# Cross-attention, gated expert block, DTW alignment, and a second expert block

A Trainium2 kernel in raw Bass, and a series of changes to it. Each change is traced through the code, then its result is given.

The kernel programs the five queues directly: the sync queue issues the DMAs printed here, the tensor engine fills eight PSUM banks with transposes and products, the scalar and vector engines evacuate and transform them, and gpsimd works on data in SBUF. It runs a latent cross-attention, a 16-expert gated block, a dynamic-time-warping alignment with a row scan and a backtrack, and an 8-expert GELU block. Products that need more precision split each fp32 operand into an F32R high part and a residue and add three products in one PSUM group. F32R operands such as `sel0`, `combT`, `be2_hi` and `be2_lo` lie over fp32 `_words` tensors of the same bytes, which gpsimd zeroes, in the case of `sel0` fills, and copies in place. Counted semaphores give all the ordering between engines: producers attach increments to their instructions and consumers wait for counts.

## The inputs

The reference program's inputs, by name, type and shape:

~~~text
x: float32 [4, 512, 128]
ctx_1024: float32 [4, 77, 128]
g_xattn: float32 [2]
g_ffn: float32 [2]
L0_xattn_ln_l_w: float32 [128]
L0_xattn_ln_l_b: float32 [128]
L0_xattn_ln_c_w: float32 [128]
L0_xattn_ln_c_b: float32 [128]
L0_xattn_Wq: float32 [128, 1024]
L0_xattn_Wkv: float32 [128, 2048]
L0_xattn_Wo: float32 [1024, 128]
L0_xattn_bo: float32 [128]
L0_ffn_gate_w: float32 [16, 128]
L0_ffn_gate_b: float32 [16]
L0_ffn_We1: float32 [16, 128, 64]
L0_ffn_be1: float32 [16, 64]
L0_ffn_We2: float32 [16, 64, 128]
L0_ffn_be2: float32 [16, 128]
L0_ffn_We3: float32 [16, 128, 64]
L0_ffn_be3: float32 [16, 64]
L0_ffn_ws1: float32 [128, 128]
L0_ffn_bs1: float32 [128]
L0_ffn_ws2: float32 [128, 128]
L0_ffn_bs2: float32 [128]
L0_ffn_ws3: float32 [128, 128]
L0_ffn_bs3: float32 [128]
L1_ffn_Wg: float32 [128, 8]
L1_ffn_alpha: float32 [8]
L1_ffn_ln_w: float32 [8, 128]
L1_ffn_ln_b: float32 [8, 128]
L1_ffn_fc1_w: float32 [8, 128, 512]
L1_ffn_fc1_b: float32 [8, 512]
L1_ffn_fc2_w: float32 [8, 512, 128]
L1_ffn_fc2_b: float32 [8, 128]
~~~

## The kernel

This version passes the check below. Parts that the changes do not touch are left out, as marked.

~~~python
from contextlib import ExitStack
import concourse.bass as bass
from concourse import mybir
ALU = mybir.AluOpType
ACT = mybir.ActivationFunctionType
AX = mybir.AxisListType
F32 = mybir.dt.float32
U32 = mybir.dt.uint32
F32R = mybir.dt.float32r
P = 128
B, N, D = 4, 512, 128
S = 77
W = 16
C = N // W
H, DH = 16, 64
HS = H * S
E0, F0 = 16, 64
E1, F1 = 8, 512
EPS = 1e-5
BIG = 1e30
KC = [128] * (HS // 128) + [HS % 128]
SCORE_HEADS = [6, 5, 5]
STEPS = S + C - 1
ROWW = W + 1
PADROWS = S + 2 * (C - 1)
E_HI, E_LO = 59874.14171519782, 1.670170079024566e-05
CHOICE = [(0, 27), (27, 54), (54, 81), (81, STEPS)]
R_COMB0, R_EXP1, R_L1 = 22, 6, 12
LO = 32
NROWS = 80
I_COLS, I_CT, I_CLT, I_WQ, I_K, I_V, I_A, I_BT, I_B = 0, 1, 2, 3, 5, 13, 21, 37, 53
N_PREP = I_B + 3 * B
BY_ACT = [n < I_A or n % 2 == 0 for n in range(N_PREP)]
def emptied(n):
    acts = sum(BY_ACT[:n + 1])
    return acts, n + 1 - acts
COL = {"ln_l_w": 0, "ln_l_b": 1, "ln_c_w": 2, "ln_c_b": 3, "bo": 4, "bs1": 5, "bs2": 6, "bs3": 7,
       "be1": 8, "be3": 16, "ln_w": 24, "ln_b": 32, "fc2_b": 40, "fc1_b": 48}
def build(nc, a, out, stage=9):
    ctx = ExitStack()
    with ctx:
        at = {}
        def sb(name, shape, dt=F32):
            at[name] = (nc.sbuf_base + 31) // 32 * 32
            return ctx.enter_context(nc.sbuf_tensor(name, shape, dt))
        def part(name, region, words, shape):
            return nc.alloc_sbuf_tensor_at(name, shape, F32R, offset=at[region] + 4 * words)
        def sem(name):
            return ctx.enter_context(nc.semaphore(name))
        X = sb("X", [P, W, D])
        Y = sb("Y", [P, W, D])
# ... lines 52 to 84 left out
        A = sb("A", [P, B, HS])
        R3 = sb("R3", [P, B * HS])
        BT = R3[:, :].rearrange("p (b n) -> p b n", b=B)
        Et = BT
        Bc = sb("Bc", [P, B, len(KC), D])
        Bs = sb("Bs", [P, len(KC), D])
        R4 = sb("R4", [P, len(KC) * N])
        PT = R4[:, :].rearrange("p (k n) -> p k n", k=len(KC))
        latb = sb("latb", [P, B, P])
        sums = sb("sums", [P, 2, H])
        we1 = sb("we1", [P, E0, F0])
        we3 = sb("we3", [P, E0, F0])
        we2 = sb("we2", [P, E0 // 2, D])
        be2 = sb("be2", [E0, D])
        ws1 = sb("ws1", [P, D])
        ws2 = sb("ws2", [P, D])
        ws3 = sb("ws3", [P, D])
        R4o = [0]
        def r4(shape_free, dt=F32, parts=P):
            n = 1
            for q in shape_free:
                n *= q
            words = n if dt == F32 or dt == U32 else (n + 1) // 2
            v = R4[0:parts, R4o[0]:R4o[0] + words]
            R4o[0] += words
            if dt != F32:
# ... lines 111 to 129 left out
        def rounded(name, shape):
            return sb(name + "_words", shape), part(name, name + "_words", 0, shape)
# ... lines 132 to 136 left out
        Av = A[:, :, :].rearrange("p b n -> p (b n)")
        def slots(region, lo, n):
            return region[:, lo:lo + n * N].rearrange("p (s n) -> p s n", s=n)
        silu = slots(Av, 0, 3)
# ... lines 141 to 165 left out
        def r3(*shape_free, parts=P):
            n = 1
            for q in shape_free:
                n *= q
            v = R3[0:parts, R3o[0]:R3o[0] + n]
            R3o[0] += n
            if len(shape_free) > 1:
                names = " ".join(f"a{k}" for k in range(len(shape_free)))
                v = v.rearrange(f"p ({names}) -> p {names}", **{f"a{k}": q for k, q in enumerate(shape_free)})
            return v
# ... lines 176 to 185 left out
        V = R4[:, STEPS * W:2 * STEPS * W].rearrange("p (t w) -> p t w", w=W)
# ... lines 187 to 200 left out
        PS = ctx.enter_context(nc.psum_tensor("PS", [P, 8, 512], F32))
        def bank(k, n=512, parts=P, lo=0):
            return PS[0:parts, k, lo:lo + n]
        Dscr = nc.dram_tensor("Dscr", [P, PADROWS * ROWW], F32, kind="Internal").ap()
        Vscr = nc.dram_tensor("Vscr", [P, STEPS * W], F32, kind="Internal").ap()
# ... lines 206 to 239 left out
        N_ROWS_DMA = len(COL)
        N_SMALL = 6
        N_CONSTS = 1 + 4 * B + 3
        COST_BANKS = [(0, 6), (6, 12), (12, 16)]
        B_GROUPS = [range(0, 4), range(4, 8), range(8, 10)]
        COMB_BANKS = [2, 5, 6, 7]
        LN_CTX, LN_LAT, LN_E0, LN_DTW, LN_G1, LN_E1 = range(6)
        def ln_wait(eng, k, w=W - 1):
            eng.wait_ge(ln_dve, B + W // 2 * (k - 1) + w // 2 + 1)
            if w > 0:
                eng.wait_ge(ln_act, W // 2 * (k - 1) + (w + 1) // 2)
# ... lines 251 to 254 left out
        def prep_out(n, copy):
            k = 2 + n % 4
            if n == I_COLS:
                copy(cols[:, 0:NROWS], bank(k, NROWS))
                return copy(cols[:, NROWS:NROWS + E0], bank(k, E0, lo=NROWS))
            if n == I_CT:
                return copy(cT[:, :, :], bank(k, B * S).rearrange("p (b s) -> p b s", b=B))
            if n < I_K:
                return copy(wqT[:, 512 * (n - I_WQ):512 * (n - I_WQ) + 512], bank(k))
            if n < I_V:
                return copy(kT[:, n - I_K, :], bank(k, B * S))
            if n < I_A:
                return copy(vT[:, n - I_V, :], bank(k, B * S))
            if n < I_B:
                dst, h = (A, n - I_A) if n < I_BT else (BT, n - I_BT)
                return copy(dst[:, :, S * h:S * h + S], bank(k, B * S).rearrange("p (b s) -> p b s", b=B))
            b, g = (n - I_B) // 3, (n - I_B) % 3
            src = PS[:, k, :].rearrange("p (k d) -> p k d", k=4)
            if g < 2:
                return copy(Bc[:, b, 4 * g:4 * g + 4, :], src)
            copy(Bc[:, b, 8, :], src[:, 0, :])
            return copy(Bc[0:KC[9], b, 9, :], src[0:KC[9], 1, :])
        @block.sync
        def _(sp):
            sp.dma_start(cn[:, :, :], a["ctx_1024"].rearrange("b s d -> s b d")).then_inc(in_ctx, 16)
            for name, src, n in (("ln_l_w", "L0_xattn_ln_l_w", 0), ("ln_l_b", "L0_xattn_ln_l_b", 0),
                                 ("ln_c_w", "L0_xattn_ln_c_w", 0), ("ln_c_b", "L0_xattn_ln_c_b", 0),
# ... lines 282 to 286 left out
                if n == 0:
                    v = v.rearrange("(o d) -> o d", o=1)
                elif name in ("be1", "be3"):
                    v = v.rearrange("(q e) i -> q (e i)", e=2)
                elif name == "fc1_b":
                    v = v.rearrange("e (f i) -> (e f) i", i=P)
                sp.dma_start(rows[COL[name]:COL[name] + max(n, 1), :], v).then_inc(in_rows, 16)
            sp.dma_start(gate_rows[:, :], a["L0_ffn_gate_w"]).then_inc(in_small, 16)
            sp.dma_start(wq, a["L0_xattn_Wq"]).then_inc(in_wq, 16)
            sp.dma_start(we1[:, :, :], a["L0_ffn_We1"].rearrange("e d i -> d e i")).then_inc(in_e0, 16)
            sp.dma_start(we3[:, :, :], a["L0_ffn_We3"].rearrange("e d i -> d e i")).then_inc(in_e0, 16)
            sp.dma_start(we2[:, :, :], a["L0_ffn_We2"].rearrange("(q e) i d -> (e i) q d", e=2)).then_inc(in_e0, 16)
            sp.dma_start(be2[:, :], a["L0_ffn_be2"]).then_inc(in_e0, 16)
            sp.dma_start(ws1[:, :], a["L0_ffn_ws1"]).then_inc(in_e0, 16)
            sp.dma_start(ws2[:, :], a["L0_ffn_ws2"]).then_inc(in_e0, 16)
            sp.dma_start(ws3[:, :], a["L0_ffn_ws3"]).then_inc(in_e0, 16)
            sp.wait_ge(prep_done, N_PREP)
            sp.dma_start(fc1, a["L1_ffn_fc1_w"].rearrange("e d f -> d e f")).then_inc(in_fc1, 16)
            sp.dma_start(fc2, a["L1_ffn_fc2_w"].rearrange("e (f i) d -> i e f d", i=P)).then_inc(in_fc2, 16)
            sp.wait_ge(dtw_init, 1)
            sp.dma_start(Dscr[:, 0:(C - 1) * ROWW], bigrow).then_inc(d_stored, 16)
            sp.dma_start(Dscr[:, (C - 1 + S) * ROWW:PADROWS * ROWW], bigrow).then_inc(d_stored, 16)
            sp.wait_ge(cost_sqrt, 1)
            sp.dma_start(Dscr[:, (C - 1) * ROWW:(C - 1 + S) * ROWW],
                         Dt.rearrange("p t w -> p (t w)")).then_inc(d_stored, 16)
            sp.wait_ge(d_stored, 48)
            sp.dma_start(Dsk.rearrange("p t w -> p (t w)"), Dskew).then_inc(d_loaded, 16)
            for n, (lo, hi) in enumerate(CHOICE):
                sp.wait_ge(choice, n + 1)
                sp.dma_start(Vscr[:, lo * W:hi * W], V[:, lo:hi, :].rearrange("p t w -> p (t w)")).then_inc(v_stored, 16)
            sp.wait_ge(v_stored, 16 * len(CHOICE))
            sp.dma_start(Vn_flat, Vskew).then_inc(v_loaded, 16)
            for g in range(4):
                sp.wait_ge(t_evac, 4 * T_OUT + g + 1)
                sp.dma_start(ov[:, 4 * g:4 * g + 4, :], X[:, 4 * g:4 * g + 4, :]).then_inc(stored, 16)
            sp.wait_ge(stored, 64)
        @block.gpsimd
        def _(g):
# ... lines 325 to 331 left out
            g.memset(block_last[:, :], 0.0).then_inc(const0, 1)
            g.memset(sel0_words[:, :, :], 0.0).then_inc(const0, 1)
            g.memset(sel1_words[:, :, :], 0.0).then_inc(const0, 1)
            g.memset(low[:, :, :], 1.0).then_inc(const0, 1)
            g.memset(Bc[:, :, len(KC) - 1, :], 0.0).then_inc(const0, 1)
            g.memset(combT_words[:, :], 0.0).then_inc(const0, 1)
            g.memset(be2_hi_words[:, :], 0.0).then_inc(const0, 1)
            g.memset(be2_lo_words[:, :], 0.0).then_inc(const0, 1)
            g.wait_ge(const0, 12)
            for b in range(B):
# ... lines 342 to 357 left out
            g.iota(iota_e[:, :], pattern=[[1, E0]], base=0, channel_multiplier=0,
                   allow_small_or_imprecise_dtypes=True).then_inc(consts, 1)
            g.affine_select(out=low[:, :, :], in_=low[:, :, :], compare_op=ALU.is_gt, fill=0.0, base=0,
                            pattern=[[1, 4], [-1, 4]], channel_multiplier=0).then_inc(consts, 1)
            for k in range(2):
                v = sel0_words[:, :, :].rearrange("k q (e i) -> k q e i", e=2)
                if k:
                    g.wait_ge(sel_ready, 2)
                g.affine_select(out=v, in_=v, compare_op=ALU.not_equal, fill=1.0, base=-LO * k,
                                pattern=[[-2, E0 // 2], [-1, 2], [0, F0]], channel_multiplier=1).then_inc(sel_ready, 1)
                g.affine_select(out=sel1_words[:, :, :], in_=sel1_words[:, :, :], compare_op=ALU.not_equal, fill=1.0,
                                base=-LO * k, pattern=[[-1, E1], [0, P]], channel_multiplier=1).then_inc(sel_ready, 1)
            g.wait_ge(sel_ready, 4)
            for words, as_f32r in ((sel0_words, sel0), (sel1_words, sel1)):
                g.tensor_copy(as_f32r[:, :, :], words[:, :, :]).then_inc(sel_ready, 1)
            for words, as_f32r in ((combT_words, combT), (be2_hi_words, be2_hi), (be2_lo_words, be2_lo)):
                g.tensor_copy(as_f32r[:, :], words[:, :]).then_inc(sel_ready, 1)
            def lat_copy(n, b, j):
                g.tensor_copy(latb[:, j, :].rearrange("p (w c) -> p w c", c=C),
                              T1[:, 4 * j:4 * j + 4, bass.ds(b * C, C)]).then_inc(lat_slot, 1)
            for j in range(4):
                g.wait_ge(t_evac, 4 * T_LAT + j + 1)
                lat_copy(j, 0, j)
            g.wait_ge(prep_act, emptied(N_PREP - 1)[0])
            g.wait_ge(prep_dve, emptied(N_PREP - 1)[1])
            g.tensor_copy(Bs[:, :, :], Bc[:, 0, :, :]).then_inc(b_slot, 1)
            with g.Fori(0, B - 1) as b:
                for j in range(4):
                    g.wait_ge(score_done, b * 12 + 3 * j + 3)
                    lat_copy(j, b + 1, j)
                g.wait_ge(pv_done, b + 2)
                g.tensor_copy(Bs[:, :, :], Bc[:, bass.ds(b + 1, 1), :, :].rearrange("p a k d -> p (a k) d")
                              ).then_inc(b_slot, 1)
            for n, (w, w_hi, w_lo) in enumerate(SPLIT0):
                g.wait_ge(w0_hi, n + 1)
                g.tensor_tensor(w_lo, w, w_hi.bitcast(F32), ALU.subtract).then_inc(w0_lo, 1)
            for k in range(4):
                r = slice(4 * k, 4 * k + 4)
                g.wait_ge(t_evac, 4 * T_E0 + k + 1)
                g.tensor_tensor(x0_lo[:, r, :], T1[:, r, :], x0_hi[:, r, :].bitcast(F32), ALU.subtract).then_inc(x0_lo_done, 1)
            g.wait_ge(be2_split, 1)
            g.wait_ge(sel_ready, 9)
            g.tensor_tensor(be2_lo[0:E0, :], be2[:, :], be2_hi[0:E0, :].bitcast(F32), ALU.subtract).then_inc(be2_split, 1)
            g.wait_ge(b1_done, 1)
            for e in range(E1):
                g.tensor_scalar(fc1[:, e, :], fc1[:, e, :], cols[:, COL["ln_w"] + e:COL["ln_w"] + e + 1], 1.0,
                                ALU.mult, ALU.mult).then_inc(fc1_scaled, 1)
            for n, (lo, hi) in enumerate(CHOICE):
                g.wait_ge(row_done, hi)
                r = slice(lo, hi)
                g.tensor_tensor(du[:, r, :], Rh[:, r, 1:1 + W], Rh[:, r, 0:W], ALU.subtract).then_inc(choice_pool, 1)
                g.tensor_tensor(V[:, r, :], Rh[:, lo + 1:hi + 1, 0:W], mh[:, r, 0:W], ALU.subtract).then_inc(choice_pool, 1)
                g.wait_ge(choice_pool, 5 * n + 2)
                g.tensor_scalar(du[:, r, :], du[:, r, :], 0.0, None, ALU.is_lt).then_inc(choice_pool, 1)
                g.tensor_scalar(V[:, r, :], V[:, r, :], 0.0, None, ALU.is_ge).then_inc(choice_pool, 1)
                g.wait_ge(choice_pool, 5 * n + 4)
                g.tensor_tensor(du[:, r, :], du[:, r, :], jj1[:, :].unsqueeze(1).to_broadcast([P, hi - lo, W]),
                                ALU.add).then_inc(choice_pool, 1)
                g.wait_ge(choice_pool, 5 * n + 5)
                g.tensor_tensor(V[:, r, :], V[:, r, :], du[:, r, :], ALU.mult).then_inc(choice, 1)
            for e in range(E1):
                g.wait_ge(fc_hi, e + 1)
                g.tensor_tensor(fc1_lo[:, e, :], fc1[:, e, :], fc1_hi[:, e, :].bitcast(F32), ALU.subtract).then_inc(fc_lo, 1)
            for e in range(E1):
                g.wait_ge(fc_hi, E1 + e + 1)
                g.tensor_tensor(fc2_lo[:, e, :, :], fc2[:, e, :, :], fc2_hi[:, e, :, :].bitcast(F32),
                                ALU.subtract).then_inc(fc_lo, 1)
            for k in range(4):
                r = slice(4 * k, 4 * k + 4)
                g.wait_ge(t_evac, 4 * T_E1 + k + 1)
                g.tensor_tensor(x1_lo[:, r, :], T2[:, r, :], x1_hi[:, r, :].bitcast(F32), ALU.subtract).then_inc(x1_lo_done, 1)
        @block.vector
        def _(v):
# ... lines 431 to 435 left out
            def col(name, k=0):
                return cols[:, COL[name] + k:COL[name] + k + 1]
            m = [0]
            def ln_step(ins):
                ins.then_inc(ln_math, 1)
                m[0] += 1
            def ln_so_far():
                v.wait_ge(ln_math, m[0])
# ... lines 444 to 476 left out
            def ln_apply(src, dst, ws, i=0, parts=P):
                if parts == P:
                    v.scalar_tensor_tensor(out=lnw[:, 12 if i == 0 else 5, :], in0=lnw[:, 3, :], scalar=-1.0,
                                           in1=lnw[:, 10 + i, :], op0=ALU.mult, op1=ALU.mult).then_inc(ln_shift, 1)
                for w in ws:
                    v.tensor_scalar(dst[:, w, :], src[:, w, :], lnw[0:parts, 3, w:w + 1],
                                    lnw[0:parts, 10 + i, w:w + 1], ALU.subtract, ALU.mult).then_inc(ln_dve, 1)
            ONE_NORM = [(1.0, EPS)]
            TWO_NORMS = [(1.0 + EPS, EPS * EPS)]
            EVEN = range(0, W, 2)
            def add_back(k):
                for g in range(4):
                    v.wait_ge(t_done, 4 * k + g + 1)
                    x4 = X[:, 4 * g:4 * g + 4, :]
                    v.tensor_tensor(x4, bank(g % 2).rearrange("p (w d) -> p w d", w=4), x4, ALU.add).then_inc(t_evac, 1)
            v.wait_ge(in_ctx, 16)
            ln_statistics(LN_CTX, cn[:, :, :], B, lambda w: None, ONE_NORM, S)
            ln_apply(cn[:, :, :], cln, range(B), parts=S)
            v.wait_ge(in_x, 16)
            ln_statistics(LN_LAT, X, W, lambda w: None, TWO_NORMS)
            ln_apply(X, Y, EVEN)
            v.wait_ge(prep_act, 1)
            for g in range(4):
                v.wait_ge(t_done, 4 * T_LAT + g + 1)
                v.tensor_scalar(T1[:, 4 * g:4 * g + 4, :], bank(g % 2).rearrange("p (w n) -> p w n", w=4),
                                col("ln_l_w"), col("ln_l_b"), ALU.mult, ALU.add).then_inc(t_evac, 1)
            for n in range(I_A, N_PREP):
                if not BY_ACT[n]:
                    v.wait_ge(prep_done, n + 1)
                    prep_out(n, lambda o, i: v.tensor_copy(o, i)).then_inc(prep_dve, 1)
            v.wait_ge(misc_act, 2)
            v.tensor_tensor(bs2g[:, :], col("bs2"), tg[:, 2:3], ALU.mult).then_inc(misc_dve, 1)
            def softmax(n, j):
                e = Et[:, j, :]
                eh = e.rearrange("p (h s) -> p h s", h=H)
                v.wait_ge(exp_done, 3 * n + 3)
                v.tensor_scalar(e, e, E_HI, E_LO, ALU.min, ALU.max).then_inc(softmax_step, 1)
                v.wait_ge(softmax_step, 4 * n + 1)
                v.tensor_reduce(sums[:, 0, :], eh, AX.X, ALU.add).then_inc(softmax_step, 1)
                v.wait_ge(softmax_step, 4 * n + 2)
                v.reciprocal(sums[:, 1, :], sums[:, 0, :]).then_inc(softmax_step, 1)
                v.wait_ge(softmax_step, 4 * n + 3)
                v.tensor_tensor(eh, eh, sums[:, 1, :].unsqueeze(2).to_broadcast([P, H, S]), ALU.mult
                                ).then_inc(softmax_step, 1)
            def attention(b, last):
                softmax(4 * b + 2, 2)
                softmax(4 * b + 3, 3)
                if not last:
                    softmax(4 * b + 4, 0)
                    softmax(4 * b + 5, 1)
                v.wait_ge(pv_done, b + 2)
                v.tensor_scalar(T2[:, :, bass.ds(b * C, C)], bank(6).rearrange("p (w c) -> p w c", w=W),
                                col("bo"), tg[:, 0:1], ALU.add, ALU.mult).then_inc(pv_free, 1)
            softmax(0, 0)
            softmax(1, 1)
# ... lines 532 to 538 left out
            def did(ins):
                ins.then_inc(route, 1)
                r[0] += 1
            def so_far():
                v.wait_ge(route, r[0])
            def per_token(x, n):
                return x.unsqueeze(2).to_broadcast([P, W, n])
# ... lines 546 to 560 left out
            def comb_low(layer, n):
                for g, k in enumerate(COMB_BANKS):
                    v.wait_ge(comb_hi, 4 * layer + g + 1)
                    r = slice(N * g, N * g + N)
                    v.tensor_tensor(combT[LO:LO + n, r], bank(k, parts=n), combT[0:n, r].bitcast(F32), ALU.subtract
                                    ).then_inc(comb_lo, 1)
# ... lines 567 to 618 left out
            def glu_unit(b, u):
                n = 9 * b + u
                u = u % 9
                v.wait_ge(silu0, n + 1)
                v.scalar_tensor_tensor(out=glu[:, u % 3, :], in0=bank(3 + u % 3),
                                       scalar=col("be3", u - 1) if u else col("bs3"), in1=silu[:, u % 3, :],
                                       op0=ALU.add, op1=ALU.mult).then_inc(glu0, 1)
            def block0(b, last):
                for u in range(9):
                    if u:
                        v.wait_ge(cb0, 8 * b + u)
                        v.wait_ge(glu0, 9 * b + u + 4)
                        v.tensor_tensor(glu[:, u % 3, :], glu[:, u % 3, :], bank(7), ALU.mult).then_inc(scaled0, 1)
                    if not (last and u == 8):
                        glu_unit(b, u + 1)
                    v.wait_ge(glu_hi_done, 9 * b + u + 1)
                    v.tensor_tensor(glu_lo[:, u % 3, :], glu[:, u % 3, :], glu_hi[:, u % 3, :].bitcast(F32),
                                    ALU.subtract).then_inc(glu_lo_done, 1)
            glu_unit(0, 0)
            with v.Fori(0, B - 1) as b:
# ... lines 639 to 649 left out
            v.wait_ge(sq_done, 1)
            v.tensor_reduce(bb, Y2[:, :, :], AX.X, ALU.add).then_inc(cost_step, 1)
            v.wait_ge(cost_step, 2)
            v.tensor_tensor(base, aab.unsqueeze(1).to_broadcast([P, W, S]), bb.unsqueeze(2).to_broadcast([P, W, S]),
                            ALU.add).then_inc(cost_step, 1)
            v.wait_ge(cost_step, 3)
            v.tensor_copy(Dt[:, :, W:ROWW], block_last[:, :].unsqueeze(1).to_broadcast([P, S, 1]))
            for k, (lo, hi) in enumerate(COST_BANKS):
                v.wait_ge(cost_mm, k + 1)
                v.scalar_tensor_tensor(out=Dt[:, :, lo:hi].rearrange("p i w -> p w i"),
                                       in0=bank(2 + k, (hi - lo) * S).rearrange("p (w i) -> p w i", i=S), scalar=-2.0,
                                       in1=base[:, lo:hi, :], op0=ALU.mult, op1=ALU.add).then_inc(cost_step, 1)
            v.wait_ge(cost_step, 6)
            v.tensor_scalar(Dt[:, :, 0:W], Dt[:, :, 0:W], 0.0, None, ALU.max).then_inc(cost_step, 1)
            v.wait_ge(dve_consts, 1)
            v.wait_ge(dtw_init, 1)
            v.wait_ge(d_loaded, 16)
            shift = [C - 1] + list(range(C - 1))
            for t in range(STEPS):
                if t:
                    v.wait_ge(row_done, t)
                    v.stream_shuffle(Rh[:, t + 1, 0:1], Rh[:, t, W + 1:W + 2], shift)
                v.tensor_tensor(mh[:, t, 0:W], Rh[:, t, 1:1 + W], Rh[:, t, 0:W], ALU.min).then_inc(pre_done, 1)
                v.wait_ge(pre_done, t + 1)
                v.tensor_tensor_scan(Rh[:, t + 1, 1:2 + W], mh[:, t, :], Dsk[:, t, :],
                                     Rh[:, t + 1, 0:1] if t else first[:, :], ALU.min, ALU.add).then_inc(row_done, 1)
            v.wait_ge(b1_done, 1)
            v.tensor_tensor(b1c[:, :], bank(7, 32), cols[:, COL["fc1_b"]:COL["fc1_b"] + 32], ALU.add
                            ).then_inc(b1_out, 1)
            v.wait_ge(v_loaded, 16)
            for n, i in enumerate(range(S - 1, -1, -1)):
                v.scalar_tensor_tensor(out=pick[:, :], in0=jj2[:, :], scalar=vals[:, i + 1:i + 2], in1=Vn[:, i, :],
                                       op0=ALU.is_le, op1=ALU.mult).then_inc(back, 1)
                v.wait_ge(back, 3 * n + 1)
                v.tensor_reduce(pickm[:, :], pick[:, :], AX.X, ALU.max).then_inc(back, 1)
                v.wait_ge(back, 3 * n + 2)
                v.tensor_reduce(vals[:, i:i + 1], pickm[:, :].to_broadcast([P, C]), AX.X, ALU.max,
                                apply_transpose=True).then_inc(back, 1)
                v.wait_ge(back, 3 * n + 3)
            v.wait_ge(vcol_done, 1)
# ... lines 690 to 722 left out
            def gelu_low(b, u):
                n = 32 * b + u
                v.wait_ge(gelu_hi_done, n + 1)
                v.tensor_tensor(gelu_lo[:, u % 4, :], gelu[:, u % 4, :], gelu_hi[:, u % 4, :].bitcast(F32),
                                ALU.subtract).then_inc(gelu_lo_done, 1)
            def block1(b, last):
                acc = T1[:, bass.ds(4 * b, 4), :].rearrange("p w n -> p (w n)")
                for u in range(3, 35):
# ... lines 731 to 737 left out
                    if u > 3 and step == 1:
                        v.wait_ge(cbs1, n + 1)
                        v.wait_ge(down1, 4 * n + 8)
                        v.scalar_tensor_tensor(out=yt[:, e % 2, :] if e else acc, in0=bank(4 + e % 2),
                                               scalar=col("fc2_b", e), in1=cbs[:, e % 2, :],
                                               op0=ALU.add, op1=ALU.mult).then_inc(y1_used, 1)
                    if step == 2 and e:
                        v.wait_ge(y1_used, n + 3)
                        if e > 1:
                            v.wait_ge(acc1, 7 * b + e - 1)
                        v.tensor_tensor(acc, acc, yt[:, e % 2, :], ALU.add).then_inc(acc1, 1)
            for u in range(3):
                gelu_low(0, u)
# ... lines 751 to 753 left out
            for g in range(4):
                v.wait_ge(t_done, 4 * T_OUT + g + 1)
                x4 = X[:, 4 * g:4 * g + 4, :]
                v.scalar_tensor_tensor(out=x4, in0=bank(g % 2).rearrange("p (w d) -> p w d", w=4), scalar=tg[:, 3:4],
                                       in1=x4, op0=ALU.mult, op1=ALU.add).then_inc(t_evac, 1)
        @block.scalar
        def _(s):
# ... lines 761 to 771 left out
            def col(name, k=0):
                return cols[:, COL[name] + k:COL[name] + k + 1]
            s.wait_ge(const0, 3)
            def bring(function):
                s.activation(unused[:, :], eps_col[:, :], function)
            def ln_root(k, f=1, n=W, parts=P):
                s.wait_ge(ln_var, k + 1)
                s.activation(lnw[0:parts, 8:8 + f, 0:n], lnw[0:parts, 6:6 + f, 0:n], ACT.Sqrt).then_inc(ln_sqrt, 1)
            def ln_odd(src, dst, i=0, count=None):
                s.wait_ge(ln_shift, count)
                for w in range(1, W, 2):
                    c = 12 if i == 0 else 5
                    s.activation(dst[:, w, :], src[:, w, :], ACT.Identity, bias=lnw[:, c, w:w + 1],
                                 scale=lnw[:, 10 + i, w:w + 1]).then_inc(ln_act, 1)
            bring(ACT.Sqrt)
            ln_root(LN_CTX, n=B, parts=S)
            for n in range(N_PREP):
                if BY_ACT[n]:
# ... lines 790 to 794 left out
                    else:
                        prep_out(n, lambda o, i: s.activation(o, i, ACT.Copy)).then_inc(prep_act, 1)
                if n == I_CLT:
                    ln_root(LN_LAT)
                    ln_odd(X, Y, count=1)
                    s.wait_ge(prep_act, 2)
                    s.activation(csq[:, :, :], cT[:, :, :], ACT.Square).then_inc(misc_act, 1)
            s.wait_ge(in_small, 16 * N_SMALL)
            s.activation(tg[:, :], gains[:, :], ACT.Tanh).then_inc(misc_act, 1)
            bring(ACT.Exp)
            def exps(n, jj):
                s.wait_ge(pt_done, 3 * n + 3)
                h0 = 0
                for k, nh in enumerate(SCORE_HEADS):
                    s.wait_ge(score_done, 3 * n + k + 1)
                    s.activation(Et[:, jj % 4, h0 * S:(h0 + nh) * S], bank(2 + (3 * jj + k) % 4, nh * S), ACT.Exp,
                                 scale=DH ** -0.5).then_inc(exp_done, 1)
                    h0 += nh
            def weights_out(n, b, j):
                for g in range(3):
# ... lines 815 to 819 left out
                    if g < 2:
                        s.activation(PT[:, k0:k0 + 4, P * j:P * j + P], src, ACT.Copy).then_inc(pt_free, 1)
                    else:
                        s.activation(PT[:, 8, P * j:P * j + P], src[:, 0, :], ACT.Copy)
                        s.activation(PT[0:KC[9], 9, P * j:P * j + P], src[0:KC[9], 1, :], ACT.Copy).then_inc(pt_free, 1)
            exps(0, 0)
            exps(1, 1)
            def attention(b, last):
                for j in range(4):
                    if not (last and j > 1):
                        exps(4 * b + j + 2, j + 2)
                    weights_out(4 * b + j, b, j)
            with s.Fori(0, B - 1) as b:
                attention(b, False)
            attention(B - 1, True)
            def t_copy(k, dst):
                for g in range(4):
                    s.wait_ge(t_done, 4 * k + g + 1)
                    s.activation(dst[:, 4 * g:4 * g + 4, :], bank(g % 2).rearrange("p (w n) -> p w n", w=4),
                                 ACT.Copy).then_inc(t_evac, 1)
            s.wait_ge(in_e0, 16 * 7)
            for w, w_hi, _ in SPLIT0:
                s.activation(w_hi, w, ACT.Copy).then_inc(w0_hi, 1)
            s.wait_ge(sel_ready, 9)
            s.activation(be2_hi[0:E0, :], be2[:, :], ACT.Copy).then_inc(be2_split, 1)
            bring(ACT.Sqrt)
            ln_root(LN_E0)
            ln_odd(X, Y, count=2)
            bring(ACT.Exp)
            def t_copy_split(k, full, high):
                for g in range(4):
                    s.wait_ge(t_done, 4 * k + g + 1)
                    src = bank(g % 2).rearrange("p (w n) -> p w n", w=4)
                    s.activation(full[:, 4 * g:4 * g + 4, :], src, ACT.Copy)
                    s.activation(high[:, 4 * g:4 * g + 4, :], src, ACT.Copy).then_inc(t_evac, 1)
            def comb_high(layer, n):
                for g, k in enumerate(COMB_BANKS):
                    s.wait_ge(combT_done, 4 * layer + g + 1)
                    s.activation(combT[0:n, N * g:N * g + N], bank(k, parts=n), ACT.Copy).then_inc(comb_hi, 1)
            s.wait_ge(b_slot, B)
            t_copy_split(T_E0, T1, x0_hi)
# ... lines 861 to 864 left out
            def silu_unit(b, u):
                s.wait_ge(up0, 9 * b + u + 1)
                u = u % 9
                s.activation(silu[:, u % 3, :], bank(u % 3), ACT.Silu,
                             bias=col("be1", u - 1) if u else col("bs1")).then_inc(silu0, 1)
            def glu_high(b, u):
                n = 9 * b + u
                if u % 9:
                    s.wait_ge(scaled0, 8 * b + u)
                else:
                    s.wait_ge(glu0, n + 4)
                s.wait_ge(down0, n + 1)
                s.activation(glu_hi[:, u % 3, :], glu[:, u % 3, :], ACT.Copy).then_inc(glu_hi_done, 1)
            def block0(b, last):
                for u in range(1, 9):
# ... lines 880 to 904 left out
            for e in range(E1):
                s.wait_ge(fc1_scaled, e + 1)
                s.activation(fc1_hi[:, e, :], fc1[:, e, :], ACT.Copy).then_inc(fc_hi, 1)
            s.wait_ge(in_fc2, 16)
            s.wait_ge(choice, len(CHOICE))
            for e in range(E1):
                s.activation(fc2_hi[:, e, :, :], fc2[:, e, :, :], ACT.Copy).then_inc(fc_hi, 1)
            for b in range(B):
                s.wait_ge(al_done, b + 1)
# ... lines 914 to 925 left out
            def gelu_unit(b, u):
                n = 32 * b + u
                s.wait_ge(up1, n + 1)
                s.wait_ge(gelu_lo_done, n + 1)
                s.activation(gelu[:, u % 4, :], bank(u % 4), ACT.Gelu_apprx_tanh, bias=b1c[:, u:u + 1]).then_inc(gelu1, 1)
            def gelu_high(b, u):
                n = 32 * b + u
                s.wait_ge(gelu1, n + 5)
                s.wait_ge(down1, n + 1)
                s.activation(gelu_hi[:, u % 4, :], gelu[:, u % 4, :], ACT.Copy).then_inc(gelu_hi_done, 1)
            s.wait_ge(b1_out, 1)
            with s.Fori(0, B) as b:
# ... lines 938 to 941 left out
        def _(pe):
# ... lines 943 to 946 left out
            def t_set(k, src, ready, after=None):
                for g in range(4):
                    n = 4 * k + g
                    if n > 1:
                        pe.wait_ge(t_evac, n - 1)
                    for w in range(4 * g, 4 * g + 4):
                        ready(w)
                        ins = pe.transpose(bank(g % 2, P, lo=P * (w % 4)), src[:, w, :], ident[:, :])
                    ins.then_inc(t_done, 1)
                    if after and g:
                        after(g - 1)
                if after:
                    after(3)
            def normed(k):
                return lambda w: ln_wait(pe, k, w)
            def logits(k, weights, n):
                def group(g):
                    pe.wait_ge(t_evac, 4 * k + g + 1)
                    for w in range(4 * g, 4 * g + 4):
                        ins = pe.matmul(bank(7, n, lo=n * w), T1[:, w, :], weights, start=True, stop=True)
                    if g == 3:
                        ins.then_inc(logits_done, 1)
                return group
            def transpose_comb(n):
                for g, k in enumerate(COMB_BANKS):
                    for q in range(4):
                        ins = pe.transpose(bank(k, P, n, P * q), comb[:, 4 * g + q, 0:n], ident[:, :])
                    ins.then_inc(combT_done, 1)
            def item(n):
                if n >= 4:
                    q = emptied(n - 4)
                    pe.wait_ge(prep_act if BY_ACT[n - 4] else prep_dve, q[0] if BY_ACT[n - 4] else q[1])
                return 2 + n % 4
            def have(n):
                q = emptied(n)
                pe.wait_ge(prep_act, q[0])
                if q[1]:
                    pe.wait_ge(prep_dve, q[1])
# ... lines 985 to 987 left out
            pe.transpose(bank(2, NROWS), rows[:, :], ident[0:NROWS, 0:NROWS])
            pe.transpose(bank(2, E0, lo=NROWS), gate_rows[:, :], ident[0:E0, 0:E0]).then_inc(prep_done, 1)
            pe.wait_ge(in_ctx, 16)
            for b in range(B):
# ... lines 992 to 1042 left out
            def transpose_weights(n, j):
                pe.wait_ge(softmax_step, 4 * n + 4)
                for g, ks in enumerate(B_GROUPS):
                    pe.wait_ge(pt_free, 3 * n + g + 1)
                    for q in ks:
                        ins = pe.transpose(bank((3 * j + g) % 2, P, KC[q], P * (q % 4)),
                                           Et[:, j, P * q:P * q + KC[q]], ident[:, :])
                    ins.then_inc(pt_done, 1)
            def attention(b, last):
                for j in range(4):
                    if not (last and j > 1):
                        scores(4 * b + j + 2, b if j < 2 else b + 1, j + 2)
                    transpose_weights(4 * b + j, j)
                pe.wait_ge(b_slot, b + 1)
                pe.wait_ge(pv_free, b + 1)
                pe.wait_ge(pt_free, 2 + 3 * (4 * b + 3) + 3)
                for q, kc in enumerate(KC):
                    ins = pe.matmul(bank(6), Bs[0:kc, q, :], PT[0:kc, q, :], start=(q == 0), stop=(q == len(KC) - 1))
                ins.then_inc(pv_done, 1)
            pe.wait_ge(t_evac, 4 * T_LAT + 4)
            scores(0, 0, 0)
            scores(1, 0, 1)
            with pe.Fori(0, B - 1) as b:
                attention(b, False)
            attention(B - 1, True)
            pe.wait_ge(pv_free, 1 + B)
            t_set(T_X1, T2, lambda w: None)
            t_set(T_E0, Y, normed(LN_E0), logits(T_E0, cols[:, NROWS:NROWS + E0], E0))
            pe.wait_ge(sel_ready, 9)
            pe.wait_ge(be2_split, 2)
            def split_product(dst, w_hi, w_lo, x_hi, x_lo, start=True, stop=True, before_last=None):
                pe.matmul(dst, w_lo, x_hi, start=start, stop=False)
                pe.matmul(dst, w_hi, x_lo, start=False, stop=False)
                if before_last is not None:
                    pe.wait_ge(*before_last)
                return pe.matmul(dst, w_hi, x_hi, start=False, stop=stop)
            def up_unit0(b, u, before_last=None):
                n = 9 * b + u
                if u > 8:
                    b, u = b + 1, u - 9
                x_hi, x_lo = (q[:, bass.ds(4 * b, 4), :].rearrange("p w n -> p (w n)") for q in (x0_hi, x0_lo))
                pe.wait_ge(glu0, n + 1)
# ... lines 1085 to 1089 left out
            def block0(b, last):
                cols_b = bass.ds(b * N, N)
                for u in range(9):
# ... lines 1093 to 1098 left out
                    if u < 8 and not (last and u > 6):
                        pe.matmul(bank(7), sel0[:, u, :], combT[:, cols_b], start=True, stop=True).then_inc(cb0, 1)
                    pe.wait_ge(glu_lo_done, 9 * b + u + 1)
                    split_product(bank(6), *((we2_hi[:, u - 1, :], we2_lo[:, u - 1, :]) if u else (ws2_hi[:, :], ws2_lo[:, :])),
                                  glu_hi[:, u % 3, :], glu_lo[:, u % 3, :], start=False, stop=(u == 8)).then_inc(down0, 1)
                    if last and u == 7:
                        pe.matmul(bank(7), sel0[:, u, :], combT[:, cols_b], start=True, stop=True).then_inc(cb0, 1)
            pe.wait_ge(w0_lo, len(SPLIT0))
            pe.wait_ge(x0_lo_done, 4)
# ... lines 1108 to 1116 left out
            t_set(T_X2, T2, lambda w: None)
            pe.wait_ge(misc_act, 2)
            for b in range(B):
                ins = pe.matmul(PS[C * b:C * b + C, 5, 0:S], ones[:, :], csq[:, b, :], start=True, stop=True)
            ins.then_inc(aab_done, 1)
            t_set(T_DTW, Y, normed(LN_DTW))
            pe.wait_ge(t_evac, 4 * T_DTW + 4)
            for k, (lo, hi) in enumerate(COST_BANKS):
                for w in range(lo, hi):
                    for b in range(B):
                        ins = pe.matmul(PS[C * b:C * b + C, 2 + k, S * (w - lo):S * (w - lo) + S],
                                        T1[:, w, C * b:C * b + C], cT[:, b, :], start=True, stop=True)
                ins.then_inc(cost_mm, 1)
            pe.wait_ge(in_fc1, 16)
            for e in range(E1):
                for f in range(4):
                    ins = pe.matmul(bank(7, 1, lo=4 * e + f), fc1[:, e, P * f:P * f + P],
                                    cols[:, COL["ln_b"] + e:COL["ln_b"] + e + 1], start=True, stop=True)
            ins.then_inc(b1_done, 1)
            pe.wait_ge(back, 3 * S)
            pe.wait_ge(dve_consts, 1)
            pe.transpose(bank(2, P, S), vals[:, 0:S], ident[:, :])
            pe.transpose(bank(2, P, S, P), vals[:, 1:S + 1], ident[:, :]).then_inc(vcol_done, 1)
            for b in range(B):
                pe.wait_ge(mask_done, b + 1)
                pe.matmul(bank(3 + b), cn[:, b, :], Mb[:, b, :], start=True, stop=True).then_inc(al_done, 1)
            pe.wait_ge(al_evac, B)
            t_set(T_X3, T2, lambda w: None)
            t_set(T_G1, Y, normed(LN_G1), logits(T_G1, wg1[:, :], E1))
# ... lines 1146 to 1148 left out
            def up_unit1(b, u, before_last=None):
                n = 32 * b + u
                if u > 31:
                    b, u = b + 1, u - 32
                e, f = u // 4, slice(P * (u % 4), P * (u % 4) + P)
                x_hi, x_lo = (q[:, bass.ds(4 * b, 4), :].rearrange("p w n -> p (w n)") for q in (x1_hi, x1_lo))
                pe.wait_ge(gelu1, n + 1)
                split_product(bank(u % 4), fc1_hi[:, e, f], fc1_lo[:, e, f], x_hi, x_lo, before_last=before_last
                              ).then_inc(up1, 1)
# ... lines 1158 to 1179 left out
_INS = ["x", "ctx_1024", "g_xattn", "g_ffn",
# ... lines 1181 to 1185 left out
def kernel(**inputs):
# ... lines 1187 to 1192 left out
    for name in _INS:
        v = _np.ascontiguousarray(inputs[name])
        arrays[f"in_{name}"] = v
        args[name] = nc.dram_tensor(f"in_{name}", v.shape, _mybir.dt.from_np(v.dtype), kind="ExternalInput").ap()
    out = nc.dram_tensor("out_0", (B, N, D), F32, kind="ExternalOutput").ap()
# ... lines 1198 to 1201 left out
~~~

## The check

Each version is built for the chip and then run in the instruction-level simulator with its race detector on. The run must end, and the outputs must be finite and agree with the reference within bounds. A version can fail by a data race (a PSUM bank conflict among them), a semaphore race, a deadlock, NaN or inf, wrong values, a read of memory that it has not written, or a refusal by the build. The simulator fills memory that was never written with NaN and refuses most reads of bytes that still belong to an earlier tile.

## Change 1, to the kernel above

~~~diff
--- before.py
+++ after.py
@@ -396,7 +396,6 @@
                 g.wait_ge(t_evac, 4 * T_E0 + k + 1)
                 g.tensor_tensor(x0_lo[:, r, :], T1[:, r, :], x0_hi[:, r, :].bitcast(F32), ALU.subtract).then_inc(x0_lo_done, 1)
             g.wait_ge(be2_split, 1)
-            g.wait_ge(sel_ready, 9)
             g.tensor_tensor(be2_lo[0:E0, :], be2[:, :], be2_hi[0:E0, :].bitcast(F32), ALU.subtract).then_inc(be2_split, 1)
             g.wait_ge(b1_done, 1)
             for e in range(E1):
~~~

The change removes gpsimd's own wait for `sel_ready` to reach 9 before the subtraction that writes `be2_lo[0:E0]`, leaving the wait on `be2_split`. Two things are to be checked: whether `be2_split` can reach 1 only after all nine `sel_ready` increments, and whether the `tensor_copy` from `be2_lo_words` into `be2_lo` is complete before the subtraction writes the same rows.

Two `affine_select` instructions in each pass of `for k in range(2)` increment `sel_ready`, which gives four. Two copies for `sel0` and `sel1` and three for `combT`, `be2_hi` and `be2_lo` add five, so nine in all. Apart from the subtraction's own, the increment of `be2_split` is on the scalar engine's `s.activation(be2_hi[0:E0, :], be2[:, :], ACT.Copy)`, and the line in front of it is `s.wait_ge(sel_ready, 9)`. Gpsimd's `g.wait_ge(be2_split, 1)` therefore passes only after all nine.

The copy of `be2_lo_words` into `be2_lo` is the last of the five, and its increment is attached to the copy itself. The GPSIMD page of the Trainium skill says that a Pool instruction completes when all eight cores are done and its writes have landed in SBUF. The ninth increment thus means that `be2_lo` is fully rewritten. The scalar copy follows it, and the subtraction follows the scalar copy, so rows 0 to 15 are written over finished zeros.

Verdict: it passes the check.

Result: the version passed the check.

## Change 2, on top of change 1

~~~diff
--- before.py
+++ after.py
@@ -503,7 +503,7 @@
                 if not BY_ACT[n]:
                     v.wait_ge(prep_done, n + 1)
                     prep_out(n, lambda o, i: v.tensor_copy(o, i)).then_inc(prep_dve, 1)
-            v.wait_ge(misc_act, 2)
+            v.wait_ge(misc_act, 1)
             v.tensor_tensor(bs2g[:, :], col("bs2"), tg[:, 2:3], ALU.mult).then_inc(misc_dve, 1)
             def softmax(n, j):
                 e = Et[:, j, :]
~~~

The change lowers the count of `misc_act` that the Vector engine awaits before it computes `bs2g` from `col("bs2")` and `tg[:, 2:3]`, from 2 to 1. Two things are to be checked: whether the first increment of `misc_act` implies that the `Tanh` into `tg` has finished, and whether any other wait the Vector engine has passed by then orders that `Tanh` before the read.

The scalar engine increments `misc_act` twice. The first is on the `Square` into `csq`, inside the preparation loop under `if n == I_CLT`, which is n = 2. The second is on `s.activation(tg[:, :], gains[:, :], ACT.Tanh)`, after that loop and after `s.wait_ge(in_small, 16 * N_SMALL)`. `N_PREP` is 65 and `emptied(64)` gives the scalar engine 43 items, so 40 evacuations still separate the first increment from the `Tanh`. A count of 1 says nothing about `tg`.

The Vector engine's last other wait in front of the read is `v.wait_ge(prep_done, n + 1)` for n = 63, a count of the tensor engine. Through `item(62)` that count reaches back to the scalar engine's item 58, no further. Its wait `prep_act, 1` concerns the very first evacuation.

Item 64 is filled after item 63 and is the scalar engine's to copy, ahead of the `Tanh`. The Vector engine copies item 63 and goes straight on to `bs2g`, where it reads `tg[:, 2:3]` before anything has written it.

Verdict: it reads memory that it has not written, or goes out of bounds.

Result: the version read memory that it had not written, or went out of bounds.

~~~text
RuntimeError: Attempt to read data for sbuf tensor tg (id: 21) accessed memory that's uninitialized
~~~

## Change 3, to the kernel above

~~~diff
--- before.py
+++ after.py
@@ -1068,7 +1068,7 @@
             pe.wait_ge(pv_free, 1 + B)
             t_set(T_X1, T2, lambda w: None)
             t_set(T_E0, Y, normed(LN_E0), logits(T_E0, cols[:, NROWS:NROWS + E0], E0))
-            pe.wait_ge(sel_ready, 9)
+            pe.wait_ge(sel_ready, 4)
             pe.wait_ge(be2_split, 2)
             def split_product(dst, w_hi, w_lo, x_hi, x_lo, start=True, stop=True, before_last=None):
                 pe.matmul(dst, w_lo, x_hi, start=start, stop=False)
~~~

The change lowers the count of `sel_ready` that the tensor engine awaits ahead of the first expert block from 9 to 4, and keeps its wait for `be2_split` to reach 2. Two things are to be checked: whether `be2_split` at 2 implies all nine `sel_ready` increments, and whether the copies into `sel0`, `sel1` and `combT` are complete before any matmul reads them.

`be2_split` is incremented by the scalar engine's copy into `be2_hi[0:E0]` and by gpsimd's subtraction into `be2_lo[0:E0]`. In front of the first stands `s.wait_ge(sel_ready, 9)`, and in front of the second `g.wait_ge(sel_ready, 9)`. A count of 2 needs both, so it needs four `affine_select` increments and five `tensor_copy` increments of `sel_ready`. The tensor engine's wait for 4 is then covered by the very next line, `pe.wait_ge(be2_split, 2)`.

The copies into `sel0`, `sel1` and `combT` carry increments five, six and seven, each attached to the copy and given at its completion. The product `pe.matmul(bank(7), sel0[:, u, :], combT[:, cols_b], start=True, stop=True)` is in `block0`, which the tensor engine runs after both waits, so those copies are complete before it reads.

The later writes of `combT` are safe too. `comb_high` follows the scalar engine's own wait for nine, and `comb_low` waits for `comb_hi`. No copy can land on top of them.

Verdict: it passes the check.

Result: the version passed the check.

## Change 4, to the kernel above

~~~diff
--- before.py
+++ after.py
@@ -95,7 +95,7 @@
         we1 = sb("we1", [P, E0, F0])
         we3 = sb("we3", [P, E0, F0])
         we2 = sb("we2", [P, E0 // 2, D])
-        be2 = sb("be2", [E0, D])
+        be2 = sb("be2", [LO + E0, D])
         ws1 = sb("ws1", [P, D])
         ws2 = sb("ws2", [P, D])
         ws3 = sb("ws3", [P, D])
@@ -296,7 +296,8 @@
             sp.dma_start(we1[:, :, :], a["L0_ffn_We1"].rearrange("e d i -> d e i")).then_inc(in_e0, 16)
             sp.dma_start(we3[:, :, :], a["L0_ffn_We3"].rearrange("e d i -> d e i")).then_inc(in_e0, 16)
             sp.dma_start(we2[:, :, :], a["L0_ffn_We2"].rearrange("(q e) i d -> (e i) q d", e=2)).then_inc(in_e0, 16)
-            sp.dma_start(be2[:, :], a["L0_ffn_be2"]).then_inc(in_e0, 16)
+            for k in (0, LO):
+                sp.dma_start(be2[k:k + E0, :], a["L0_ffn_be2"]).then_inc(in_e0, 16)
             sp.dma_start(ws1[:, :], a["L0_ffn_ws1"]).then_inc(in_e0, 16)
             sp.dma_start(ws2[:, :], a["L0_ffn_ws2"]).then_inc(in_e0, 16)
             sp.dma_start(ws3[:, :], a["L0_ffn_ws3"]).then_inc(in_e0, 16)
@@ -395,9 +396,9 @@
                 r = slice(4 * k, 4 * k + 4)
                 g.wait_ge(t_evac, 4 * T_E0 + k + 1)
                 g.tensor_tensor(x0_lo[:, r, :], T1[:, r, :], x0_hi[:, r, :].bitcast(F32), ALU.subtract).then_inc(x0_lo_done, 1)
-            g.wait_ge(be2_split, 1)
+            g.wait_ge(be2_split, 2)
             g.wait_ge(sel_ready, 9)
-            g.tensor_tensor(be2_lo[0:E0, :], be2[:, :], be2_hi[0:E0, :].bitcast(F32), ALU.subtract).then_inc(be2_split, 1)
+            g.tensor_tensor(be2_lo[0:E0, :], be2[0:E0, :], be2_hi[0:E0, :].bitcast(F32), ALU.subtract).then_inc(be2_split, 1)
             g.wait_ge(b1_done, 1)
             for e in range(E1):
                 g.tensor_scalar(fc1[:, e, :], fc1[:, e, :], cols[:, COL["ln_w"] + e:COL["ln_w"] + e + 1], 1.0,
@@ -841,7 +842,8 @@
             for w, w_hi, _ in SPLIT0:
                 s.activation(w_hi, w, ACT.Copy).then_inc(w0_hi, 1)
             s.wait_ge(sel_ready, 9)
-            s.activation(be2_hi[0:E0, :], be2[:, :], ACT.Copy).then_inc(be2_split, 1)
+            for k in (0, LO):
+                s.activation(be2_hi[k:k + E0, :], be2[k:k + E0, :], ACT.Copy).then_inc(be2_split, 1)
             bring(ACT.Sqrt)
             ln_root(LN_E0)
             ln_odd(X, Y, count=2)
@@ -1069,7 +1071,7 @@
             t_set(T_X1, T2, lambda w: None)
             t_set(T_E0, Y, normed(LN_E0), logits(T_E0, cols[:, NROWS:NROWS + E0], E0))
             pe.wait_ge(sel_ready, 9)
-            pe.wait_ge(be2_split, 2)
+            pe.wait_ge(be2_split, 3)
             def split_product(dst, w_hi, w_lo, x_hi, x_lo, start=True, stop=True, before_last=None):
                 pe.matmul(dst, w_lo, x_hi, start=start, stop=False)
                 pe.matmul(dst, w_hi, x_lo, start=False, stop=False)
~~~

The change gives `be2` a second copy of its rows at partition `LO`, loads it with an extra DMA, copies both into `be2_hi`, and raises the `be2_split` counts. Two things are to be checked: whether the scalar engine's `in_e0` wait covers every DMA whose data it and later engines read, and whether the `be2_hi` rows from `LO` pair with the low rows of `combT`.

The sync queue now issues eight DMAs on `in_e0`: `we1`, `we3`, `we2`, `be2` at rows 0 and `LO`, `ws1`, `ws2` and `ws3`. Each adds 16, for a total of 128. The scalar engine still has `s.wait_ge(in_e0, 16 * 7)`, which is 112. No wait stands between the eight issues, so all can be in flight together.

The DMA page of the Trainium skill says that a transfer's engines finish independently, that completion is not in issue order, and that increments of a later DMA can fill the count for an earlier one. Any seven of the eight give 7 × 16 = 112. If the seven are all but the load of `be2[LO:LO + E0]`, the wait passes and the second `be2_hi` copy reads rows 32 to 47 before they land. If `we1` is the missing one, the count is met just the same. The wait does not determine which data it covers, which is a semaphore race.

The pairing itself is right: `comb_low` writes `combT[LO:LO + n, r]`, so row 32 + e belongs to expert e in both operands.

Verdict: it fails with a semaphore race.

Result: the version failed with a semaphore race.

~~~text
SemaphoreRace: Activation (I-2989) waits for semaphore $107 in_e0 >= 112, which can be met by SP (I-98) (incremented it to 16), SP (I-99) (incremented it to 32), SP (I-100) (incremented it to 48), SP (I-101) (incremented it to 64), SP (I-102) (incremented it to 80), SP (I-103) (incremented it to 96), SP (I-104) (incremented it to 112) and also by SP (I-99) (incremented it to 32), SP (I-100) (incremented it to 48), SP (I-101) (incremented it to 64), SP (I-102) (incremented it to 80), SP (I-103) (incremented it to 96), SP (I-104) (incremented it to 112), SP (I-105) (incremented it to 128): on hardware the wait may pass after either.
~~~

## Change 5, to the kernel above

~~~diff
--- before.py
+++ after.py
@@ -840,7 +840,6 @@
             s.wait_ge(in_e0, 16 * 7)
             for w, w_hi, _ in SPLIT0:
                 s.activation(w_hi, w, ACT.Copy).then_inc(w0_hi, 1)
-            s.wait_ge(sel_ready, 9)
             s.activation(be2_hi[0:E0, :], be2[:, :], ACT.Copy).then_inc(be2_split, 1)
             bring(ACT.Sqrt)
             ln_root(LN_E0)
~~~

The change removes the scalar engine's wait for `sel_ready` to reach 9 before its copy of `be2` into `be2_hi[0:E0]`. Two things are to be checked: whether other semaphores order gpsimd's `tensor_copy` into `be2_hi` before the scalar engine's write, and whether gpsimd's `tensor_copy` into `combT` is ordered before the writes of `comb_high`.

Gpsimd issues its five copies, the one into `be2_hi` among them, ahead of every `lat_copy` and every copy into `Bs`. The Trainium skill's TensorE page calls GPSIMD a strict FIFO per Q7 core, so a completed `Bs` copy, counted in `b_slot`, means that all cores finished the earlier copies. The tensor engine runs `pe.wait_ge(b_slot, b + 1)` in each `attention(b)`. Its 16 `scores` calls give three `score_done` each, the rate at which gpsimd waits (`b * 12 + 3 * j + 3`). The scalar engine's `exps(15, ...)` needs `score_done` at 48, and call 16 stands in `attention(3)`, after the tensor engine has seen `b_slot` at 3. That `exps` precedes the `be2_hi` copy on the scalar queue, so the zeros are in place first.

For `combT`, the scalar engine runs `s.wait_ge(b_slot, B)` before `t_copy_split(T_E0, T1, x0_hi)`. `b_slot` reaches 4 by one copy plus three trips. `comb_high` needs `combT_done`, and the routing behind it starts from logits that wait for that split's `t_evac`. The copy into `combT` is complete before either.

Verdict: it passes the check.

Result: the version passed the check.

## Change 6, to the kernel above

~~~diff
--- before.py
+++ after.py
@@ -95,7 +95,7 @@
         we1 = sb("we1", [P, E0, F0])
         we3 = sb("we3", [P, E0, F0])
         we2 = sb("we2", [P, E0 // 2, D])
-        be2 = sb("be2", [E0, D])
+        be2 = sb("be2", [LO + E0, D])
         ws1 = sb("ws1", [P, D])
         ws2 = sb("ws2", [P, D])
         ws3 = sb("ws3", [P, D])
@@ -296,7 +296,8 @@
             sp.dma_start(we1[:, :, :], a["L0_ffn_We1"].rearrange("e d i -> d e i")).then_inc(in_e0, 16)
             sp.dma_start(we3[:, :, :], a["L0_ffn_We3"].rearrange("e d i -> d e i")).then_inc(in_e0, 16)
             sp.dma_start(we2[:, :, :], a["L0_ffn_We2"].rearrange("(q e) i d -> (e i) q d", e=2)).then_inc(in_e0, 16)
-            sp.dma_start(be2[:, :], a["L0_ffn_be2"]).then_inc(in_e0, 16)
+            for k in (0, LO):
+                sp.dma_start(be2[k:k + E0, :], a["L0_ffn_be2"]).then_inc(in_e0, 16)
             sp.dma_start(ws1[:, :], a["L0_ffn_ws1"]).then_inc(in_e0, 16)
             sp.dma_start(ws2[:, :], a["L0_ffn_ws2"]).then_inc(in_e0, 16)
             sp.dma_start(ws3[:, :], a["L0_ffn_ws3"]).then_inc(in_e0, 16)
@@ -395,9 +396,9 @@
                 r = slice(4 * k, 4 * k + 4)
                 g.wait_ge(t_evac, 4 * T_E0 + k + 1)
                 g.tensor_tensor(x0_lo[:, r, :], T1[:, r, :], x0_hi[:, r, :].bitcast(F32), ALU.subtract).then_inc(x0_lo_done, 1)
-            g.wait_ge(be2_split, 1)
+            g.wait_ge(be2_split, 2)
             g.wait_ge(sel_ready, 9)
-            g.tensor_tensor(be2_lo[0:E0, :], be2[:, :], be2_hi[0:E0, :].bitcast(F32), ALU.subtract).then_inc(be2_split, 1)
+            g.tensor_tensor(be2_lo[0:E0, :], be2[0:E0, :], be2_hi[0:E0, :].bitcast(F32), ALU.subtract).then_inc(be2_split, 1)
             g.wait_ge(b1_done, 1)
             for e in range(E1):
                 g.tensor_scalar(fc1[:, e, :], fc1[:, e, :], cols[:, COL["ln_w"] + e:COL["ln_w"] + e + 1], 1.0,
@@ -837,11 +838,12 @@
                     s.wait_ge(t_done, 4 * k + g + 1)
                     s.activation(dst[:, 4 * g:4 * g + 4, :], bank(g % 2).rearrange("p (w n) -> p w n", w=4),
                                  ACT.Copy).then_inc(t_evac, 1)
-            s.wait_ge(in_e0, 16 * 7)
+            s.wait_ge(in_e0, 16 * 8)
             for w, w_hi, _ in SPLIT0:
                 s.activation(w_hi, w, ACT.Copy).then_inc(w0_hi, 1)
             s.wait_ge(sel_ready, 9)
-            s.activation(be2_hi[0:E0, :], be2[:, :], ACT.Copy).then_inc(be2_split, 1)
+            for k in (0, LO):
+                s.activation(be2_hi[k:k + E0, :], be2[k:k + E0, :], ACT.Copy).then_inc(be2_split, 1)
             bring(ACT.Sqrt)
             ln_root(LN_E0)
             ln_odd(X, Y, count=2)
@@ -1069,7 +1071,7 @@
             t_set(T_X1, T2, lambda w: None)
             t_set(T_E0, Y, normed(LN_E0), logits(T_E0, cols[:, NROWS:NROWS + E0], E0))
             pe.wait_ge(sel_ready, 9)
-            pe.wait_ge(be2_split, 2)
+            pe.wait_ge(be2_split, 3)
             def split_product(dst, w_hi, w_lo, x_hi, x_lo, start=True, stop=True, before_last=None):
                 pe.matmul(dst, w_lo, x_hi, start=start, stop=False)
                 pe.matmul(dst, w_hi, x_lo, start=False, stop=False)
~~~

The change loads `be2` a second time at partition `LO`, copies both row groups into `be2_hi`, and raises the scalar engine's `in_e0` count and the `be2_split` counts. Two things are to be checked: whether the `in_e0` and `be2_split` counts match the increments that must precede each wait, and whether the `be2_hi` rows from `LO` pair with the low rows of `combT`.

Eight DMAs increment `in_e0` by 16: `we1`, `we3`, `we2`, two for `be2`, `ws1`, `ws2` and `ws3`. The scalar engine's `s.wait_ge(in_e0, 16 * 8)` asks for 128, which only all eight together can give. The loop `for k in (0, LO)` then adds 2 to `be2_split`. Gpsimd waits for 2, so both `be2_hi` copies are finished when it reads `be2[0:E0, :]` and `be2_hi[0:E0, :]`; its subtraction makes 3, and the tensor engine waits for 3. Each count equals the sum of the increments in front of it.

`be2` now has `LO + E0` = 48 rows, and the copies fill `be2_hi` rows 0 to 15 and 32 to 47. `s.wait_ge(sel_ready, 9)` still stands in front of them, so gpsimd's zeros in `be2_hi` are complete before they are overwritten. `comb_high` puts the high gates in `combT[0:n]` and `comb_low` the residues in `combT[LO:LO + n, r]`. Row 32 + e holds expert e in both operands, so the contraction gains the rounded bias times the gate's residue, a correct small term.

Verdict: it passes the check.

Result: the version passed the check.
